# A change to a kernel

A Trainium2 kernel in raw Bass. Each change is traced through the code before it is run; then its result is given, and at the end why.

## The inputs

The reference program's inputs, by name, type and shape:

~~~text
x: float32 [4, 1024, 512]
cond_1024: float32 [4, 512]
mask_BxS_bf1: bool [4, 1024]
L0_cond_torus_dist: float32 [1, 1024, 1024]
L0_cond_ln1_g: float32 [512]
L0_cond_ln1_b: float32 [512]
L0_cond_Wqkv: float32 [512, 1536]
L0_cond_Wout: float32 [512, 512]
L0_cond_torus_scale: float32 [16]
L0_cond_ln2_g: float32 [512]
L0_cond_ln2_b: float32 [512]
L0_cond_W1: float32 [512, 2048]
L0_cond_b1: float32 [2048]
L0_cond_W2: float32 [2048, 512]
L0_cond_b2: float32 [512]
L0_cond_Wt: float32 [512, 1024]
L0_cond_bt: float32 [1024]
L1_cond_g1: float32 [512]
L1_cond_w_ada1: float32 [1024, 512]
L1_cond_b_ada1: float32 [1024]
L1_cond_w_qkv: float32 [1536, 512]
L1_cond_b_qkv: float32 [1536]
L1_cond_w_proj: float32 [512, 512]
L1_cond_b_proj: float32 [512]
L1_cond_g2: float32 [512]
L1_cond_w_ada2: float32 [1024, 512]
L1_cond_b_ada2: float32 [1024]
L1_cond_w_fc1: float32 [2048, 512]
L1_cond_b_fc1: float32 [2048]
L1_cond_w_fc2: float32 [512, 2048]
L1_cond_b_fc2: float32 [512]
~~~

## The kernel

This version passes the check below. Parts that the changes do not touch are left out, as marked.

~~~python
from contextlib import ExitStack
import concourse.bass as bass
from concourse import mybir
F32, F32R, BF16, U8 = mybir.dt.float32, mybir.dt.float32r, mybir.dt.bfloat16, mybir.dt.uint8
ACT, ALU, AX = mybir.ActivationFunctionType, mybir.AluOpType, mybir.AxisListType
P = 128
B, L, D, H, F = 4, 1024, 512, 16, 2048
HD = D // H
T = B * L
DC, FC, LT = D // P, F // P, L // P
BLK = 512
NBLK, TPB = T // BLK, BLK // P
NT = T // P
INV_SQRT_HD = float(HD) ** -0.5
LN_EPS, RMS_EPS, Q_EPS = 1e-5, 1e-6, 1e-5
# ... lines 16 to 20 left out
    def up(self, by=1):
        self.n += by
        return self.h, by
class Engine:
    def __init__(self, e, own):
        self.e, self.own, self.seen = e, own, {}
    def wait_ge(self, sem, value):
        value += sem.base
        if value > self.seen.get(sem, 0):
            self.e.wait_ge(sem.h, value)
            self.seen[sem] = value
    def settle(self):
        self.wait_ge(self.own, self.own.n - self.own.base)
class Ring:
    def __init__(self, bufs):
        self.bufs, self.n, self.freed, self.at = bufs, 0, [()] * len(bufs), {}
    def take(self, eng, key, *freed):
        k = self.n % len(self.bufs)
        self.n += 1
        for sem, value in self.freed[k]:
            eng.wait_ge(sem, value)
        self.freed[k] = freed
        self.at[key] = self.bufs[k]
        return self.bufs[k]
class Loads:
    def __init__(self, bufs, sems):
        self.bufs, self.sems, self.n, self.freed, self.at = bufs, sems, 0, [()] * len(bufs), {}
    def take(self, eng, key, n_dma, *freed):
        k = self.n % len(self.bufs)
        self.n += 1
        for sem, value in self.freed[k]:
            eng.wait_ge(sem, value)
        self.freed[k] = freed
        self.at[key] = self.bufs[k], self.sems[k], self.sems[k].n - self.sems[k].base + 16 * n_dma
        return self.bufs[k], self.sems[k]
    def ready(self, eng, key):
        buf, sem, value = self.at[key]
        eng.wait_ge(sem, value)
        return buf
class Stores:
    def __init__(self, bufs, sems, n_dma=1):
        self.bufs, self.sems, self.n_dma = bufs, sems, n_dma
    def room(self, eng, i):
        k, before = i % len(self.bufs), i // len(self.bufs)
        eng.wait_ge(self.sems[k], 16 * self.n_dma * before)
        return self.bufs[k]
    def of(self, i):
        k = i % len(self.bufs)
        return self.bufs[k], self.sems[k]
    def done(self, eng):
        for sem in self.sems:
# ... lines 72 to 81 left out
class Stage:
    def __init__(self, K, name):
        self.K, self.nc, self.name, self.sems, self.n = K, K.nc, name, [], 0
# ... lines 85 to 92 left out
    def sem(self):
        s = self.K.spare.pop(0) if self.K.spare else self.K.new_sem()
        s.base = s.n
        self.sems.append(s)
        return s
    def sb(self, name, shape, dt=F32):
        return self.ctx.enter_context(self.nc.sbuf_tensor(f"{name}", shape, dt))
    def ps(self, name, shape, dt=F32):
# ... lines 101 to 105 left out
    def loads(self, name, n, shape, dt=F32):
        return Loads([self.sb(f"{name}{i}", shape, dt) for i in range(n)], [self.sem() for _ in range(n)])
    def stores(self, name, n, shape, dt=F32, n_dma=1):
        return Stores([self.sb(f"{name}{i}", shape, dt) for i in range(n)], [self.sem() for _ in range(n)], n_dma)
# ... lines 110 to 112 left out
def stage_qkv0(K):
    nc, a, pe, dve, act, pool, sp = K.nc, K.a, K.pe, K.dve, K.act, K.pool, K.sp
    with Stage(K, "A") as S:
# ... lines 116 to 118 left out
        hT = S.sb("hT", [P, DC, BLK])
        hi = [S.sb(f"hThi{i}", [P, DC, BLK], F32R) for i in range(2)]
        lo = [S.sb(f"hTlo{i}", [P, DC, BLK], F32R) for i in range(2)]
# ... lines 122 to 132 left out
        s_whi, s_wlo = S.sem(), S.sem()
        s_var, s_pow, s_x, s_turned, s_hT, s_hi, s_lo = (S.sem() for _ in range(7))
        s_mm, s_qhi, s_qlo, s_v = (S.sem() for _ in range(4))
        x_rows = a["x"].rearrange("b l d -> (b l) d")
        N_CONST = 7
        def load_x(i):
            x, s = xs.take(sp, i, 1, (s_turned, DC * (i + 1)))
            nc.sync.dma_start(x[:], x_rows[i * BLK:(i + 1) * BLK, :].rearrange("(t p) d -> p t d", p=P)).then_inc(*s.up(16))
        def load_w(j):
            t, s = wtmp.take(sp, j, 1, (s_wlo, j + 1))
            nc.sync.dma_start(t[:], a["L0_cond_Wqkv"][:, j * D:(j + 1) * D].rearrange("(c p) n -> p c n", p=P)).then_inc(*s.up(16))
# ... lines 144 to 169 left out
        def turn(i):
            x = xs.at[i][0]
            pe.wait_ge(s_x, i + 1)
            for c in range(DC):
                ps = ps_r.take(pe, ("turned", i, c), (s_hT, DC * i + c + 1))
# ... lines 175 to 177 left out
        def tensor_program():
# ... lines 179 to 185 left out
            for i in range(NBLK):
                h, l = hi[i % 2], lo[i % 2]
                pe.wait_ge(s_lo, i + 1)
                for j in range(2 * DC + TPB):
                    if j == 6 and i + 1 < NBLK:
                        turn(i + 1)
                    if j < 2 * DC:
                        pe.wait_ge(s_wlo, j // DC + 1)
                        ps = ps_r.take(pe, ("mm", i, j), (s_qlo, 2 * DC * i + j + 1))
# ... lines 195 to 198 left out
                    else:
                        t = j - 2 * DC
                        pe.wait_ge(s_wlo, 3)
                        ps = ps_r.take(pe, ("mm", i, j), (s_v, TPB * i + t + 1))
# ... lines 203 to 214 left out
        def modulate(i):
# ... lines 216 to 218 left out
            for c in range(DC):
                act.wait_ge(s_turned, DC * i + c + 1)
                nc.scalar.activation(hT[:, c, :], ps_r.at["turned", i, c][:], ACT.Identity, bias=K.B0[:, c, b:b + 1],
                                     scale=K.G0[:, c, b:b + 1]).then_inc(*s_hT.up())
        def scalar_program():
# ... lines 224 to 229 left out
            for i in range(NBLK):
                for j in range(2 * DC):
# ... lines 232 to 235 left out
                    nc.scalar.activation(sg[:, 0, :], ps_r.at["mm", i, j][:], ACT.Copy,
                                         scale=-INV_SQRT_HD if j < DC else 1.0).then_inc(*s_qhi.up())
# ... lines 238 to 241 left out
        def stats(i):
            x = xs.ready(dve, i)
            st, mv, v = stat[i % 2], mean[i % 2], wk[i % 2][:, 0, :]
            for t in range(TPB):
                nc.vector.bn_stats(st[:, t, :], x[:, t, :]).then_inc(*dve.own.up())
            dve.settle()
            for t in range(TPB):
                nc.vector.bn_aggr(mv[:, t, :], st[:, t, :]).then_inc(*dve.own.up())
            dve.settle()
            nc.vector.tensor_scalar(v, mv[:, :, 1], 1.0, LN_EPS, ALU.mult, ALU.add).then_inc(*s_var.up())
        def normalise(i):
            x, mv = xs.at[i][0], mean[i % 2]
            v, r, t_ = (wk[i % 2][:, n, :] for n in range(3))
            dve.wait_ge(s_pow, i + 1)
            nc.vector.tensor_tensor(t_, r, r, ALU.mult).then_inc(*dve.own.up())
            dve.settle()
            nc.vector.tensor_tensor(t_, t_, v, ALU.mult).then_inc(*dve.own.up())
            dve.settle()
            nc.vector.tensor_scalar(t_, t_, -0.5, 1.5, ALU.mult, ALU.add).then_inc(*dve.own.up())
            dve.settle()
            nc.vector.tensor_tensor(r, r, t_, ALU.mult).then_inc(*dve.own.up())
            dve.settle()
            for t in range(TPB):
                op = nc.vector.tensor_scalar(x[:, t, :], x[:, t, :], mv[:, t, 0:1], wk[i % 2][:, 1, t:t + 1], ALU.subtract, ALU.mult)
            op.then_inc(*s_x.up())
        def low_half(i):
            dve.wait_ge(s_hi, i + 1)
            if i >= 2:
                dve.wait_ge(s_mm, (2 * DC + TPB) * (i - 1))
            nc.vector.tensor_tensor(lo[i % 2][:], hT[:], hi[i % 2][:], ALU.subtract).then_inc(*s_lo.up())
        def vector_program():
            dve.wait_ge(s_ident, 1)
            nc.vector.tensor_copy(K.identb[:], K.ident[:]).then_inc(*dve.own.up())
# ... lines 275 to 279 left out
            nc.vector.tensor_tensor(tp[:], pt[:], btT[:].unsqueeze(2).to_broadcast([P, 2 * DC, B]), ALU.add).then_inc(*dve.own.up())
            dve.settle()
            nc.vector.tensor_scalar(tp[:, 0:DC, :], tp[:, 0:DC, :], 1.0, None, ALU.add).then_inc(*dve.own.up())
# ... lines 283 to 286 left out
            nc.vector.tensor_tensor(K.B0[:], K.B0[:], tp[:, DC:, :], ALU.add).then_inc(*s_mod.up())
            nc.vector.tensor_scalar(K.cpad[:], mkr8[:], -NEG, NEG, ALU.mult, ALU.add).then_inc(*dve.own.up())
# ... lines 289 to 291 left out
            for i in range(NBLK):
                for j in range(2 * DC):
                    sg = qst.bufs[(2 * DC * i + j) % len(qst.bufs)]
                    dve.wait_ge(s_qhi, 2 * DC * i + j + 1)
                    nc.vector.scalar_tensor_tensor(sg[:, 1, :], ps_r.at["mm", i, j][:], -INV_SQRT_HD if j < DC else 1.0, sg[:, 0, :],
                                                   ALU.mult, ALU.subtract).then_inc(*s_qlo.up())
# ... lines 298 to 303 left out
        def gpsimd_program():
            nc.gpsimd.memset(K.ident[:], 0.0).then_inc(*pool.own.up())
# ... lines 306 to 311 left out
            for i in range(NBLK):
                pool.wait_ge(s_var, i + 1)
                nc.gpsimd.tensor_tensor(wk[i % 2][:, 1, :], wk[i % 2][:, 0, :], K.mhalf[:], ALU.pow).then_inc(*s_pow.up())
                pool.wait_ge(s_hT, DC * (i + 1))
                if i >= 2:
                    pool.wait_ge(s_mm, (2 * DC + TPB) * (i - 1))
                nc.gpsimd.tensor_scalar(hi[i % 2][:], hT[:], 1.0, 1.0, ALU.mult, ALU.mult).then_inc(*s_hi.up())
# ... lines 319 to 329 left out
def stage_attention(K, lay):
    nc, a, pe, dve, act, pool, sp = K.nc, K.a, K.pe, K.dve, K.act, K.pool, K.sp
    bias = lay == 0
# ... lines 333 to 335 left out
    with Stage(K, f"T{lay}") as S:
# ... lines 337 to 349 left out
        s_score, s_min, s_exp, s_turn, s_pv, s_ov, s_ovT, s_rec, s_out = (S.sem() for _ in range(9))
        s_cp_act, s_cp_dve = S.sem(), S.sem()
        if bias:
            dist = S.sb("dist", [P, LT, L])
            s_dist = [S.sem() for _ in range(LT)]
# ... lines 355 to 363 left out
        def load_pair(p):
# ... lines 365 to 370 left out
            for n, (qp, kp) in enumerate((("hi", "hi"), ("hi", "lo"), ("lo", "hi"))):
                rows = slice(n * HD, (n + 1) * HD)
                nc.sync.dma_start(qs[rows, :, :].bitcast(F32), part("q", qp)).then_inc(*s_q.up(16))
                nc.sync.dma_start(ks[rows, :, :].bitcast(F32), part("k", kp)).then_inc(*s_k.up(16))
# ... lines 375 to 379 left out
        def store_group(g):
# ... lines 381 to 383 left out
            nc.sync.dma_start(K.o_s[b * L:(b + 1) * L, h * HD:(h + GRP) * HD].rearrange("(t p) d -> p t d", p=P), buf[:]).then_inc(*s.up(16))
# ... lines 385 to 401 left out
        def score(s):
# ... lines 403 to 405 left out
            ps = sp_r.take(pe, s, (s_min, s + 1))
# ... lines 407 to 410 left out
        def turn_output(n):
            ps = pt_r.take(pe, ("out", n), (s_out, n + 1))
# ... lines 413 to 430 left out
        def turn(s):
            sn = sn_b[s % 5]
            pe.wait_ge(s_exp, s + 1)
            for g in range(2):
                ps = pt_r.take(pe, ("turn", s, g), copied(s, g))
                for i in range(HALF):
                    op = nc.tensor.transpose(ps[:, i, :], sn[:, (g * HALF + i) * P:(g * HALF + i + 1) * P], K.ident[:])
# ... lines 438 to 449 left out
        def copy_turned(s, g, engine):
# ... lines 451 to 456 left out
            dst, src = pT[n % 2][:, g * HALF:(g + 1) * HALF, t * P:(t + 1) * P], pt_r.at["turn", s, g][:]
            if engine is act:
                nc.scalar.activation(dst, src, ACT.Copy).then_inc(*s_cp_act.up())
            else:
                nc.vector.tensor_copy(dst, src).then_inc(*s_cp_dve.up())
        def exponential(s):
# ... lines 463 to 467 left out
            nc.scalar.activation(sn[:], sn[:], ACT.Exp, scale=-1.0, bias=mn[n % 3][:, t:t + 1],
                                 accum_out=sums[n % 5][:, t:t + 1]).then_inc(*s_exp.up())
        def scalar_program():
            for s in range(N_TILES + V_LAG + 1):
# ... lines 472 to 474 left out
                if n >= 0 and t == 0:
# ... lines 476 to 478 left out
                    nc.scalar.activation(ov[n % 2][:], po[:], ACT.Copy).then_inc(*s_ov.up())
# ... lines 480 to 482 left out
        def minimum(s):
# ... lines 484 to 491 left out
            if bias:
                dve.wait_ge(s_bias, s + 1)
                nc.vector.tensor_tensor_reduce(sn[:], sp_r.at[s][:], bt[s % 2][:], 1.0, 3.4e38, ALU.add, ALU.min, m).then_inc(*s_min.up())
            else:
                nc.vector.tensor_scalar(sn[:], sp_r.at[s][:], 1.0, None, ALU.mult, ALU.min, m).then_inc(*s_min.up())
        def output(n):
            b, h = divmod(n, H)
            buf = og.room(dve, n // GRP)
            two = QW // P
            sm, ps = sums[n % 5], pt_r.at["out", n]
            dve.wait_ge(s_rec, n + 1)
            dve.wait_ge(s_ovT, n + 1)
            hc = slice(h % GRP * HD, (h % GRP + 1) * HD)
            for i in range(two):
                op = nc.vector.tensor_tensor(buf[:].rearrange("p (g i) d -> p i g d", i=two)[:, i, :, hc],
                                             ps[:, i, :].rearrange("p (g d) -> p g d", d=HD),
# ... lines 508 to 524 left out
        def gpsimd_program():
            if not bias:
# ... lines 527 to 541 left out
def rstd_start(K, v, var, scale, eps, s_var):
    K.nc.vector.tensor_scalar(v, var, scale, eps, ALU.mult, ALU.add).then_inc(*s_var.up())
def rstd_pow(K, r, v, s_pow):
    K.nc.gpsimd.tensor_tensor(r, v, K.mhalf[:, 0:1], ALU.pow).then_inc(*s_pow.up())
def rstd_end(K, v, r, t):
    nc, dve = K.nc, K.dve
    nc.vector.tensor_scalar(t, r, r, v, ALU.mult, ALU.mult).then_inc(*dve.own.up())
    dve.settle()
    nc.vector.tensor_scalar(t, t, -0.5, 1.5, ALU.mult, ALU.add).then_inc(*dve.own.up())
    dve.settle()
    nc.vector.tensor_tensor(r, r, t, ALU.mult).then_inc(*dve.own.up())
    dve.settle()
SRC = {"qkv": "w_qkvT", "proj": "w_projT", "fc1": "w_fc1T", "fc2": "w_fc2T", "ada1": "w_ada1T", "ada2": "w_ada2T"}
SHAPE = {"qkv": (D, 3 * D), "proj": (D, D), "fc1": (D, F), "fc2": (F, D), "ada1": (D, 2 * D), "ada2": (D, 2 * D)}
TERN_ORDER = ((4, "ada1"), (5, "ada2"), (0, "qkv"), (1, "proj"), (2, "fc1"), (3, "fc2"))
CH = 2 * D
def pieces(n):
    rows, cols = SHAPE[n]
    wide = CH if cols % CH == 0 else D
    tall = CH // wide
    return [(slice(c * P, (c + tall) * P), slice(n0, n0 + wide), wide)
            for c in range(0, rows // P, tall) for n0 in range(0, cols, wide)]
N_MLP_W = F // 256
def stage_mlp0(K):
    nc, a, pe, dve, act, pool, sp = K.nc, K.a, K.pe, K.dve, K.act, K.pool, K.sp
    outer = ExitStack()
    with outer:
        sb = lambda name, shape, dt=F32: outer.enter_context(nc.sbuf_tensor(name, shape, dt))
        w1h, w1l = sb("w1h", [P, DC, F], F32R), sb("w1l", [P, DC, F], F32R)
        w2h, w2l = sb("w2h", [P, FC, D], F32R), sb("w2l", [P, FC, D], F32R)
        raw_b = [sb(f"wraw{i}", [P, 2 * D]) for i in range(2)]
        stage_outproj(K, w1h, w1l, w2h, w2l, raw_b)
        stage_fc0(K, w1h, w1l, w2h, w2l, raw_b)
def stage_outproj(K, w1h, w1l, w2h, w2l, raw_b):
    nc, a, pe, dve, act, pool, sp = K.nc, K.a, K.pe, K.dve, K.act, K.pool, K.sp
    with Stage(K, "C") as S:
# ... lines 578 to 595 stand in the diff
            pieces_w.append((a["L0_cond_W1"][:, cols], w1h[:, :, cols], w1l[:, :, cols], DC, 256))
            pieces_w.append((a["L0_cond_W2"][cols, :], w2h[:, 2 * j:2 * j + 2, :], w2l[:, 2 * j:2 * j + 2, :], 2, D))
        def load_w(j):
            src, _, _, kc, n = pieces_w[j]
            buf, s = raw.take(sp, j, 1, (s_wlo, j + 1))
            nc.sync.dma_start(buf[:].rearrange("p (c n) -> p c n", n=n), src.rearrange("(c p) n -> p c n", p=P)).then_inc(*s.up(16))
        def split_hi(j):
            _, hi_w, _, _, n = pieces_w[j]
            buf = raw.ready(act, j)
            nc.scalar.activation(hi_w, buf[:].rearrange("p (c n) -> p c n", n=n), ACT.Copy).then_inc(*s_whi.up())
        def split_lo(j):
# ... lines 607 to 637 stand in the diff
                        buf, sem = buf_r.of(i)
# ... lines 639 to 738 stand in the diff
        scalar_program()
        gpsimd_program()
def stage_fc0(K, w1h, w1l, w2h, w2l, raw_b):
    nc, a, pe, dve, act, pool, sp = K.nc, K.a, K.pe, K.dve, K.act, K.pool, K.sp
    LAG = 2
    with Stage(K, "M") as S:
        raw = Loads(raw_b, [S.sem() for _ in range(2)])
        b1T = S.sb("b1T", [P, FC])
        hi_l, lo_l = S.loads("mhi", 2, [P, DC, BLK], F32R), S.loads("mlo", 2, [P, DC, BLK], F32R)
        gf = [S.sb(f"gf{i}", [P, BLK]) for i in range(2)]
        gh = [S.sb(f"gh{i}", [P, BLK], F32R) for i in range(3)]
        gl = [S.sb(f"gl{i}", [P, BLK], F32R) for i in range(3)]
        bpb, xb2 = S.sb("bpb", [P, D]), S.sb("xb2", [P, D])
        s_bpb, s_xb, s_xbst = S.sem(), S.sem(), S.sem()
        x_l = S.loads("xM", 4, [P, D])
        tern = S.stores("tern", 2, [P, 2 * D], BF16)
        pf_r = S.ps_ring("pf", 3, [P, BLK])
        pacc = [S.ps(f"pacc{i}", [P, D]) for i in range(4)]
        misc = S.ps("pmisc", [P, D])
        asum, wsc = S.sb("asum", [P, 16]), S.sb("wsc", [P, 1])
        cn2, cm2, cs, ct2 = S.sb("cn2", [64, D]), S.sb("cm", [64, 1]), S.sb("cs", [B, 1]), S.sb("ct", [64, 2])
        cn, cm = cn2[0:B, :], cm2[0:B, :]
        half_rows = [slice(32 * half, 32 * half + B) for half in range(2)]
        cqT = S.sb("cqT", [P, DC, B], BF16)
        s_b1, s_cond, s_em, s_emst = S.sem(), S.sem(), S.sem(), S.sem()
        s_f1, s_gf, s_gh, s_gl, s_f2, s_x2, s_xst = (S.sem() for _ in range(7))
        s_asum, s_tot, s_totr, s_tern, s_raw, s_cn, s_cT, s_cq, s_ada, s_emb, s_embr = (S.sem() for _ in range(11))
        work = []
        for i, n in TERN_ORDER:
            work += [("sum", i, n, c, piece) for c, piece in enumerate(pieces(n))]
            work.append(("mean", i, n, 0, None))
            work += [("tern", i, n, c, piece) for c, piece in enumerate(pieces(n))]
            if n.startswith("ada"):
                work.append(("emb", i, n, 0, None))
        at = {}
        n_raw = n_tern = 0
        for kind, i, n, c, piece in work:
            if kind in ("sum", "tern"):
                at[kind, n, c] = n_raw
                n_raw += 1
            if kind == "tern":
                at["store", n, c] = n_tern
                n_tern += 1
        N_STEP = NBLK * FC
        def load_h2(i):
            cols = slice(i * BLK, (i + 1) * BLK)
            for r, half in ((hi_l, "hi"), (lo_l, "lo")):
                buf, s = r.take(sp, i, 1, (s_f1, FC * (i + 1)))
                nc.sync.dma_start(buf[:].bitcast(F32), K.h2_s[half][:, cols].rearrange("(c p) t -> p c t", p=P)).then_inc(*s.up(16))
        def sync_work(kind, i, n, c, piece):
            if kind == "emb":
                j = i - 4
                sp.wait_ge(s_emb, 2 * j + 2)
                for half, r in enumerate(half_rows):
# ... lines 793 to 799 left out
            rows, cols, wide = piece
            buf, s = raw.take(sp, (kind, n, c), 1, (s_raw, at[kind, n, c] + 1))
            nc.sync.dma_start(buf[:].rearrange("p (c n) -> p c n", n=wide), a[SRC[n]][rows, cols].rearrange("(c p) n -> p c n", p=P)).then_inc(*s.up(16))
        def load_ada_bias(name):
            for half, r in enumerate(half_rows):
                nc.sync.dma_start(cn2[r, :], a[name][half * D:(half + 1) * D].partition_broadcast(B)).then_inc(*s_em.up(16))
        def sync_store(kind, i, n, c, piece):
            if kind != "tern" or n.startswith("ada"):
                return
            rows, cols, wide = piece
            k = at["store", n, c]
            buf, s = tern.of(k)
            sp.wait_ge(s_tern, k + 1)
            nc.sync.dma_start(K.tern_s[n][rows, cols].rearrange("(c p) n -> p c n", p=P),
                              buf[:].rearrange("p (c n) -> p c n", n=wide)).then_inc(*s.up(16))
        def sync_program():
# ... lines 816 to 821 left out
            for u in range(N_STEP):
# ... lines 823 to 832 left out
                if f == 4:
                    for t in range(TPB):
                        rows = slice(i * BLK + t * P, i * BLK + (t + 1) * P)
                        x, s = x_l.take(sp, (i, t), 1, (s_xst, 16 * (TPB * i + t + 1)), (s_xb, TPB * i + t + 1))
                        nc.sync.dma_start(x[:], K.x1_s[rows, :]).then_inc(*s.up(16))
# ... lines 838 to 844 left out
        def store_x2(i):
            for t in range(TPB):
                rows = slice(i * BLK + t * P, i * BLK + (t + 1) * P)
# ... lines 848 to 850 left out
                nc.sync.dma_start(K.x2_s[rows, :], x_l.at[i, t][0][:]).then_inc(*s_xst.up(16))
                sp.wait_ge(s_xb, TPB * i + t + 1)
                nc.sync.dma_start(K.x2b_s[rows, :], xb2[:]).then_inc(*s_xbst.up(16))
        def fc1(u):
            i, f = divmod(u, FC)
            h, l = hi_l.ready(pe, i), lo_l.ready(pe, i)
            ps = pf_r.take(pe, u, (s_gf, u + 1))
            for n, (w, x) in enumerate(((w1h, h), (w1h, l), (w1l, h))):
                for d in range(DC):
                    op = nc.tensor.matmul(ps[:], w[:, d, f * P:(f + 1) * P], x[:, d, :], start=n + d == 0, stop=n == 2 and d == DC - 1)
            op.then_inc(*s_f1.up())
        def fc2(u):
# ... lines 863 to 865 left out
            for t in range(TPB):
                if f == 0:
                    pe.wait_ge(s_x2, TPB * (i - 1) + t + 1 if i else 0)
                for n, (x, w) in enumerate(((h, w2h), (h, w2l), (l, w2h))):
                    op = nc.tensor.matmul(pacc[t][:], x[:, t * P:(t + 1) * P], w[:, f, :], start=f == 0 and n == 0, stop=f == FC - 1 and n == 2)
                op.then_inc(*s_f2.up())
        def tensor_work(kind, i, n, c, piece):
            if kind == "mean":
                q = [m for _, m in TERN_ORDER].index(n)
                pe.wait_ge(s_asum, sum(len(pieces(m)) for _, m in TERN_ORDER[:q + 1]))
# ... lines 876 to 883 left out
            if kind == "tern" and n.startswith("ada"):
                k = at["store", n, c]
# ... lines 886 to 903 left out
        def scalar_program():
            act.wait_ge(s_b1, 16)
            for u in range(N_STEP):
# ... lines 907 to 910 left out
                nc.scalar.activation(gf[u % 2][:], pf_r.at[u][:], ACT.Gelu_apprx_tanh, bias=b1T[:, f:f + 1]).then_inc(*s_gf.up())
# ... lines 912 to 914 left out
                nc.scalar.activation(gh[u % 3][:], gf[u % 2][:], ACT.Copy).then_inc(*s_gh.up())
        def vector_work(kind, i, n, c, piece):
            q = [m for _, m in TERN_ORDER].index(n)
            if kind == "sum":
# ... lines 919 to 921 left out
                nc.vector.tensor_reduce(asum[:, c:c + 1], buf[:], AX.X, ALU.add, apply_absolute_value=True).then_inc(*s_asum.up())
                dve.wait_ge(s_asum, s_asum.n - s_asum.base)
                nc.vector.engine_nop().then_inc(*s_raw.up())
            elif kind == "mean":
                rows, cols = SHAPE[n]
                w = K.wmean[:, i:i + 1]
                dve.wait_ge(s_tot, q + 1)
                nc.vector.tensor_reduce(w, misc[:, 0:len(pieces(n))], AX.X, ALU.add).then_inc(*s_totr.up())
                dve.wait_ge(s_totr, q + 1)
                nc.vector.tensor_scalar(w, w, 1.0 / (rows * cols), Q_EPS, ALU.mult, ALU.max).then_inc(*dve.own.up())
# ... lines 932 to 934 left out
            elif kind == "tern":
                buf, k = raw.ready(dve, (kind, n, c)), at["store", n, c]
                nc.vector.tensor_scalar(buf[:], buf[:], wsc[:], ROUND, ALU.mult, ALU.add).then_inc(*dve.own.up())
                dve.settle()
                nc.vector.tensor_scalar(buf[:], buf[:], ROUND, 1.0, ALU.subtract, ALU.min).then_inc(*dve.own.up())
# ... lines 940 to 946 left out
                nc.vector.tensor_scalar(tern.of(k)[0][:], buf[:], -1.0, None, ALU.max).then_inc(*s_tern.up())
                dve.wait_ge(s_tern, k + 1)
                nc.vector.engine_nop().then_inc(*s_raw.up())
            else:
# ... lines 951 to 956 left out
                for half, r in enumerate(half_rows):
                    nc.vector.scalar_tensor_tensor(cn2[r, :], misc[r, :], ct2[r, j:j + 1], cn2[r, :],
                                                   ALU.mult, ALU.add).then_inc(*s_embr.up())
                    dve.wait_ge(s_embr, 2 * j + half + 1)
                    nc.vector.tensor_scalar(cn2[r, :], cn2[r, :], 1.0 if half == 0 else 0.0, None, ALU.add).then_inc(*s_emb.up())
# ... lines 962 to 967 left out
        def vector_program():
# ... lines 969 to 979 left out
            nc.vector.tensor_scalar(cn, cn, cs[:, 0:1], ROUND, ALU.mult, ALU.add).then_inc(*dve.own.up())
            dve.settle()
            nc.vector.tensor_scalar(cn, cn, ROUND, 127.0, ALU.subtract, ALU.min).then_inc(*s_cn.up())
            dve.wait_ge(s_cT, 1)
            nc.vector.tensor_copy(cqT[:], misc[:, 0:DC * B].rearrange("p (c b) -> p c b", b=B)).then_inc(*s_cq.up())
            for u in range(N_STEP + LAG):
                if u < N_STEP:
# ... lines 987 to 989 left out
                    nc.vector.tensor_tensor(gl[u % 3][:], gf[u % 2][:], gh[u % 3][:], ALU.subtract).then_inc(*s_gl.up())
                i, f = divmod(u - LAG, FC)
                if u >= LAG and f == FC - 1:
                    for t in range(TPB):
                        x = x_l.ready(dve, (i, t))
                        dve.wait_ge(s_f2, TPB * (u - LAG) + t + 1)
                        nc.vector.tensor_tensor(x[:], pacc[t][:], x[:], ALU.add).then_inc(*s_x2.up())
                    dve.wait_ge(s_bpb, 16)
                    for t in range(TPB):
# ... lines 999 to 1002 left out
                        nc.vector.tensor_tensor(xb2[:], x_l.at[i, t][0][:], bpb[:], ALU.add).then_inc(*s_xb.up())
# ... lines 1004 to 1009 left out
def load_ada(K, S, i, s_g, s_b):
# ... lines 1011 to 1016 left out
    def ready(b, s_G):
        K.pool.wait_ge(s_g, 16)
        K.pool.wait_ge(s_b[b], 32)
        nc.gpsimd.tensor_tensor(G[:, b, :], G[:, b, :], gg[:], ALU.mult).then_inc(*s_G.up())
# ... lines 1021 to 1028 left out
def stage_qkv1(K):
    nc, a, pe, dve, act, pool, sp = K.nc, K.a, K.pe, K.dve, K.act, K.pool, K.sp
    with Stage(K, "D") as S:
        wq = S.sb("wtqkv", [P, DC, 3 * D], BF16)
        bT, bqT, bvb = S.sb("bqkT", [P, 2 * DC]), S.sb("bqT", [P, DC]), S.sb("bvb", [P, D])
        x_l = S.loads("xD", 6, [P, D])
# ... lines 1035 to 1045 left out
        s_w, s_b, s_g, s_sq, s_var, s_pow, s_xn, s_xm, s_step, s_jk, s_xq, s_dq, s_dg = (S.sem() for _ in range(13))
        s_T, s_xT, s_bc, s_tb, s_mm, s_tm, s_qhi, s_qlo, s_v, s_G, s_bq = (S.sem() for _ in range(11))
        s_ada = [S.sem() for _ in range(B)]
        N_GRP = 2 * DC + TPB
        TAIL = 9
        def load_x(i):
            x, s = x_l.take(sp, i, 1, (s_xn, i + 1))
            nc.sync.dma_start(x[:], K.x2_s[i * P:(i + 1) * P, :]).then_inc(*s.up(16))
# ... lines 1054 to 1085 left out
        def turn(i):
            blk, t = divmod(i, TPB)
            ps = pt_r.take(pe, i, (s_xT, i + 1))
# ... lines 1089 to 1096 left out
        def tensor_program():
            pe.wait_ge(s_w, 16)
            for s in range(NT + TAIL):
                for i, j in groups(s):
                    x = xT[i % 3]
                    pe.wait_ge(s_xT, TPB * (i + 1))
                    if j < 2 * DC:
                        ps = ps_r.take(pe, (i, j), (s_tm, 2 * DC * i + j + 1))
                        for d in range(DC):
                            op = nc.tensor.matmul(ps[:], wq[:, d, j * P:(j + 1) * P], x[:, d, :], start=d == 0, stop=d == DC - 1)
                    else:
                        t = j - 2 * DC
                        ps = ps_r.take(pe, (i, j), (s_v, TPB * i + t + 1))
# ... lines 1110 to 1225 left out
def stage_mlp1(K):
    nc, a, pe, dve, act, pool, sp = K.nc, K.a, K.pe, K.dve, K.act, K.pool, K.sp
    with Stage(K, "F") as S:
# ... lines 1229 to 1231 left out
        o_l, x_l = S.loads("oF", 3, [P, D]), S.loads("xF", 4, [P, D])
# ... lines 1233 to 1243 left out
        hT = [S.sb(f"hTF{i}", [P, FC, P], BF16) for i in range(2)]
# ... lines 1245 to 1249 left out
        s_so, s_jo, s_oq, s_To, s_oT, s_pp, s_x3, s_sq, s_rs, s_xb, s_G = (S.sem() for _ in range(11))
        s_xg, s_sx, s_jx, s_rc, s_xq, s_Tx, s_xT, s_f1, s_ga, s_gb = (S.sem() for _ in range(10))
        s_sh, s_jh, s_hq, s_Th, s_hT, s_f2, s_y = (S.sem() for _ in range(7))
        out_rows = K.out.rearrange("b l d -> (b l) d")
        TAIL = 7
        def col(i, c):
            return sm[i % 12][:, c:c + 1]
        def load_tile(i):
            rows = slice(i * P, (i + 1) * P)
            o, s = o_l.take(sp, i, 1, (s_jo, i + 1))
            nc.sync.dma_start(o[:], K.o_s[rows, :]).then_inc(*s.up(16))
            x, s = x_l.take(sp, i, 1, (s_x3, i + 1))
            nc.sync.dma_start(x[:], K.x2b_s[rows, :]).then_inc(*s.up(16))
# ... lines 1263 to 1286 left out
        def turn_o(i):
            pe.wait_ge(s_oq, i + 1)
            if i >= 1:
                pe.wait_ge(s_oT, i)
            if i >= 2:
                pe.wait_ge(s_xT, i - 1)
            for c in range(DC):
                op = nc.tensor.transpose(px[:, c * P:(c + 1) * P], oq[i % 2][:, c * P:(c + 1) * P], K.identb[:])
            op.then_inc(*s_To.up())
        def project(i):
            pe.wait_ge(s_wp, 16)
            pe.wait_ge(s_oT, i + 1)
            if i >= 1:
                pe.wait_ge(s_x3, i)
            for d in range(DC):
                op = nc.tensor.matmul(pp[:], oT[i % 2][:, d, :], wp[:, d, :], start=d == 0, stop=d == DC - 1)
            op.then_inc(*s_pp.up())
# ... lines 1304 to 1324 left out
        def turn_h(i, g):
            pe.wait_ge(s_hq, i + 1)
            if 2 * i + g >= 1:
                pe.wait_ge(s_hT, 2 * i + g)
            for c in range(8):
                op = nc.tensor.transpose(ph[:, c * P:(c + 1) * P], hq[i % 2][:, (8 * g + c) * P:(8 * g + c + 1) * P], K.identb[:])
            op.then_inc(*s_Th.up())
# ... lines 1332 to 1427 left out
        def scale(i, dst, src, m):
# ... lines 1429 to 1436 left out
        def residual(i):
            x = x_l.ready(dve, i)
            dve.wait_ge(s_pp, i + 1)
            if i >= 4:
                dve.wait_ge(s_xb, i - 3)
                dve.wait_ge(s_sq, i - 3)
            dve.settle()
            nc.vector.scalar_tensor_tensor(x3[i % 4][:], pp[:], col(i, 2), x[:], ALU.mult, ALU.add).then_inc(*s_x3.up())
# ... lines 1445 to 1451 left out
        def normalise(i):
            dve.wait_ge(s_rs, i + 1)
            dve.wait_ge(s_xg, i + 1)
            nc.vector.scalar_tensor_tensor(xn[i % 3][:], xn[i % 3][:], col(i, 5), Sh[:, i * P // L, :], ALU.mult, ALU.add).then_inc(*dve.own.up())
# ... lines 1456 to 1526 left out
        def inverse_root(i):
            v, r, t = col(i, 4), col(i, 5), col(i, 6)
            pool.wait_ge(s_sq, i + 1)
            nc.gpsimd.tensor_scalar(v, col(i, 3), 1.0 / D, RMS_EPS, ALU.mult, ALU.add).then_inc(*pool.own.up())
            pool.settle()
            nc.gpsimd.tensor_tensor(r, v, K.mhalf[:, 0:1], ALU.pow).then_inc(*pool.own.up())
            pool.settle()
            nc.gpsimd.tensor_scalar(t, r, r, v, ALU.mult, ALU.mult).then_inc(*pool.own.up())
            pool.settle()
            nc.gpsimd.tensor_scalar(t, t, -0.5, 1.5, ALU.mult, ALU.add).then_inc(*pool.own.up())
            pool.settle()
            nc.gpsimd.tensor_tensor(r, r, t, ALU.mult).then_inc(*s_rs.up())
# ... lines 1539 to 1555 left out
        K = Kernel(nc, top, a, out)
        def scratch(name, shape, dt=F32):
            return nc.dram_tensor(name, shape, dt, kind="Internal").ap()
        K.qk_s = {(w, p): scratch(f"s_{w}{p}", (D, T)) for w in "qk" for p in ("hi", "lo")}
        K.v_s, K.o_s = scratch("s_v", (T, D)), scratch("s_o", (T, D))
        K.x1_s, K.x2_s, K.x2b_s = (scratch("s_" + n, (T, D)) for n in ("x1", "x2", "x2b"))
        K.h2_s = {p: scratch(f"s_h2{p}", (D, T)) for p in ("hi", "lo")}
        K.tern_s = {n: scratch("s_t" + n, SHAPE[n], BF16) for n in ("qkv", "proj", "fc1", "fc2")}
        K.emb_s = {i: scratch(f"s_emb{i}", (B, 2, D)) for i in (1, 2)}
        sb = lambda name, shape, dt=F32: top.enter_context(nc.sbuf_tensor(name, shape, dt))
        K.ident, K.identb, K.ones = sb("ident", [P, P]), sb("identb", [P, P], BF16), sb("ones", [P, P])
        K.G0, K.B0, K.ascale = sb("G0", [P, DC, B]), sb("B0", [P, DC, B]), sb("ascale", [P, H])
        K.cpad, K.mhalf = sb("cpad", [B, L], F32R), sb("mhalf", [P, TPB])
        K.round, K.wmean = sb("round", [P, 1]), sb("wmean", [P, 6])
# ... lines 1570 to 1596 left out
~~~

## The check

Each version is built for the chip and then run in the instruction-level simulator with its race detector on. The run must end, and the outputs must be finite and agree with the reference within bounds. A version can fail by a data race, a semaphore race, a deadlock, NaN or inf, wrong values, a read of memory that it has not written, or a refusal by the build. The simulator fills memory that was never written with NaN and refuses most reads of bytes that still belong to an earlier tile.

## Change 1, to the kernel above

~~~diff
--- before.py
+++ after.py
@@ -578,18 +578,19 @@
         raw = Loads(raw_b, [S.sem() for _ in range(2)])
         wo_hi, wo_lo = S.sb("wo_hi", [P, DC, D], F32R), S.sb("wo_lo", [P, DC, D], F32R)
         g2, b2, b2b = S.sb("ln2g", [P, DC]), S.sb("ln2b", [P, DC]), S.sb("b2b", [P, D])
-        o_l, x_l = S.loads("oC", 3, [P, D]), S.loads("xC", 4, [P, D])
+        o_l, x_l = S.loads("oC", 3, [P, D]), S.loads("xC", 5, [P, D])
         oh = [S.sb(f"oChi{i}", [P, DC, P], F32R) for i in range(2)]
         ol = [S.sb(f"oClo{i}", [P, DC, P], F32R) for i in range(2)]
         xb = S.stores("xbC", 2, [P, D])
         xh = [S.sb(f"xhC{i}", [P, D]) for i in range(2)]
-        st = [S.sb(f"statC{i}", [P, 12]) for i in range(4)]
+        st = [S.sb(f"statC{i}", [P, 12]) for i in range(8)]
         hT = [S.sb(f"hTC{i}", [P, DC, P]) for i in range(2)]
-        hi, lo = S.stores("hChi", 3, [P, DC, P], F32R), S.stores("hClo", 3, [P, DC, P], F32R)
+        hi, lo = S.stores("hChi", 3, [P, DC, P], F32R), S.stores("hClo", 2, [P, DC, P], F32R)
         po_r, pm_r, px_r = S.ps_ring("pCo", 2, [P, D]), S.ps_ring("pCm", 3, [P, D]), S.ps_ring("pCx", 2, [P, D])
         s_vec = S.sem()
         s_whi, s_wlo = S.sem(), S.sem()
-        s_To, s_oh, s_ol, s_mm, s_x, s_var, s_pow, s_xh, s_Tx, s_hT, s_hi, s_lo, s_xb = (S.sem() for _ in range(13))
+        s_To, s_oh, s_ol, s_mm, s_x, s_bn, s_ag, s_rs, s_xh, s_Tx, s_hT, s_hi, s_lo, s_xb = (S.sem() for _ in range(14))
+        TAIL = 9
         pieces_w = [(a["L0_cond_Wout"][c * P:(c + 2) * P, :], wo_hi[:, c:c + 2, :], wo_lo[:, c:c + 2, :], 2, D) for c in (0, 2)]
         for j in range(N_MLP_W):
             cols = slice(j * 256, (j + 1) * 256)
@@ -607,31 +608,36 @@
             _, hi_w, lo_w, _, n = pieces_w[j]
             dve.wait_ge(s_whi, j + 1)
             nc.vector.tensor_tensor(lo_w, raw.at[j][0][:].rearrange("p (c n) -> p c n", n=n), hi_w, ALU.subtract).then_inc(*s_wlo.up())
-        def load_tile(i):
-            rows = slice(i * P, (i + 1) * P)
+        def load_o(i):
             o, s = o_l.take(sp, i, 1, (s_To, i + 1))
-            nc.sync.dma_start(o[:], K.o_s[rows, :]).then_inc(*s.up(16))
+            nc.sync.dma_start(o[:], K.o_s[i * P:(i + 1) * P, :]).then_inc(*s.up(16))
+        def load_x(i):
             x, s = x_l.take(sp, i, 1, (s_xh, i + 1), (s_xb, i + 1))
-            nc.sync.dma_start(x[:], a["x"].rearrange("b l d -> (b l) d")[rows, :]).then_inc(*s.up(16))
+            nc.sync.dma_start(x[:], a["x"].rearrange("b l d -> (b l) d")[i * P:(i + 1) * P, :]).then_inc(*s.up(16))
         def sync_program():
             load_w(0)
-            load_tile(0)
+            load_o(0)
             load_w(1)
+            load_o(1)
+            load_x(0)
+            load_x(1)
             for dst, src in ((g2, a["L0_cond_ln2_g_cols"]), (b2, a["L0_cond_ln2_b_cols"]), (b2b, a["L0_cond_b2"].partition_broadcast(P))):
                 nc.sync.dma_start(dst[:], src).then_inc(*s_vec.up(16))
-            load_tile(1)
-            for s in range(NT + 4):
+            load_o(2)
+            for s in range(NT + TAIL):
+                if s % 2 == 0 and 2 + s // 2 < len(pieces_w):
+                    load_w(2 + s // 2)
+                if s + 3 < NT:
+                    load_o(s + 3)
                 if s + 2 < NT:
-                    load_tile(s + 2)
-                if 0 <= s - 2 < NT:
-                    i = s - 2
+                    load_x(s + 2)
+                if 0 <= s - 4 < NT:
+                    i = s - 4
                     sp.wait_ge(s_xb, i + 1)
                     buf, sem = xb.of(i)
                     nc.sync.dma_start(K.x1_s[i * P:(i + 1) * P, :], buf[:]).then_inc(*sem.up(16))
-                if s % 2 == 0 and 2 + s // 2 < len(pieces_w):
-                    load_w(2 + s // 2)
-                if 0 <= s - 4 < NT:
-                    i = s - 4
+                if 0 <= s - 8 < NT:
+                    i = s - 8
                     rows = slice(i * P, (i + 1) * P)
                     sp.wait_ge(s_lo, i + 1)
                     for buf_r, half in ((hi, "hi"), (lo, "lo")):
@@ -639,100 +645,124 @@
                         nc.sync.dma_start(K.h2_s[half][:, rows].rearrange("(c p) t -> p c t", p=P), buf[:].bitcast(F32)).then_inc(*sem.up(16))
             for r in (xb, hi, lo):
                 r.done(sp)
+        def turn_o(i):
+            ps, o = po_r.take(pe, i, (s_ol, i + 1)), o_l.ready(pe, i)
+            for c in range(DC):
+                op = nc.tensor.transpose(ps[:, c * P:(c + 1) * P], o[:, c * P:(c + 1) * P], K.ident[:])
+            op.then_inc(*s_To.up())
+        def project(i):
+            ps = pm_r.take(pe, i, (s_x, i + 1))
+            pe.wait_ge(s_ol, i + 1)
+            pe.wait_ge(s_wlo, 2)
+            for n, (x, w) in enumerate(((oh[i % 2], wo_hi), (oh[i % 2], wo_lo), (ol[i % 2], wo_hi))):
+                for d in range(DC):
+                    op = nc.tensor.matmul(ps[:], x[:, d, :], w[:, d, :], start=n + d == 0, stop=n == 2 and d == DC - 1)
+            op.then_inc(*s_mm.up())
+        def turn_h(i):
+            ps = px_r.take(pe, i, (s_hT, i + 1))
+            pe.wait_ge(s_xh, i + 1)
+            for c in range(DC):
+                op = nc.tensor.transpose(ps[:, c * P:(c + 1) * P], xh[i % 2][:, c * P:(c + 1) * P], K.ident[:])
+            op.then_inc(*s_Tx.up())
         def tensor_program():
-            for s in range(NT + 4):
+            for s in range(NT + TAIL):
+                if 0 <= s - 2 < NT:
+                    project(s - 2)
+                if 0 <= s - 5 < NT:
+                    turn_h(s - 5)
                 if s < NT:
-                    ps, o = po_r.take(pe, s, (s_ol, s + 1)), o_l.ready(pe, s)
-                    for c in range(DC):
-                        op = nc.tensor.transpose(ps[:, c * P:(c + 1) * P], o[:, c * P:(c + 1) * P], K.ident[:])
-                    op.then_inc(*s_To.up())
-                if 0 <= s - 1 < NT:
-                    i = s - 1
-                    ps = pm_r.take(pe, i, (s_x, i + 1))
-                    pe.wait_ge(s_ol, i + 1)
-                    pe.wait_ge(s_wlo, 2)
-                    for n, (x, w) in enumerate(((oh[i % 2], wo_hi), (oh[i % 2], wo_lo), (ol[i % 2], wo_hi))):
-                        for d in range(DC):
-                            op = nc.tensor.matmul(ps[:], x[:, d, :], w[:, d, :], start=n + d == 0, stop=n == 2 and d == DC - 1)
-                    op.then_inc(*s_mm.up())
-                if 0 <= s - 3 < NT:
-                    i = s - 3
-                    ps = px_r.take(pe, i, (s_hT, i + 1))
-                    pe.wait_ge(s_xh, i + 1)
-                    for c in range(DC):
-                        op = nc.tensor.transpose(ps[:, c * P:(c + 1) * P], xh[i % 2][:, c * P:(c + 1) * P], K.ident[:])
-                    op.then_inc(*s_Tx.up())
+                    turn_o(s)
+        def o_high(i):
+            act.wait_ge(s_To, i + 1)
+            if i >= 2:
+                act.wait_ge(s_mm, i - 1)
+            nc.scalar.activation(oh[i % 2][:], po_r.at[i][:].rearrange("p (c t) -> p c t", t=P), ACT.Copy).then_inc(*s_oh.up())
+        def affine(i):
+            act.wait_ge(s_vec, 48)
+            if i >= 2:
+                act.wait_ge(s_lo, i - 1)
+            act.wait_ge(s_Tx, i + 1)
+            for c in range(DC):
+                op = nc.scalar.activation(hT[i % 2][:, c, :], px_r.at[i][:, c * P:(c + 1) * P], ACT.Identity,
+                                          bias=b2[:, c:c + 1], scale=g2[:, c:c + 1])
+            op.then_inc(*s_hT.up())
+        def h_high(i):
+            buf = hi.room(act, i)
+            act.wait_ge(s_hT, i + 1)
+            nc.scalar.activation(buf[:], hT[i % 2][:], ACT.Copy).then_inc(*s_hi.up())
         def scalar_program():
             split_hi(0)
             split_hi(1)
-            for s in range(NT + 4):
+            for s in range(NT + TAIL):
+                if 0 <= s - 7 < NT:
+                    h_high(s - 7)
+                if 0 <= s - 6 < NT:
+                    affine(s - 6)
                 if s < NT:
-                    act.wait_ge(s_To, s + 1)
-                    if s >= 2:
-                        act.wait_ge(s_mm, s - 1)
-                    nc.scalar.activation(oh[s % 2][:], po_r.at[s][:].rearrange("p (c t) -> p c t", t=P), ACT.Copy).then_inc(*s_oh.up())
+                    o_high(s)
                 if s % 2 == 0 and 2 + s // 2 < len(pieces_w):
                     split_hi(2 + s // 2)
-                if 0 <= s - 3 < NT:
-                    i = s - 3
-                    act.wait_ge(s_vec, 48)
-                    if i >= 2:
-                        act.wait_ge(s_lo, i - 1)
-                    act.wait_ge(s_Tx, i + 1)
-                    for c in range(DC):
-                        op = nc.scalar.activation(hT[i % 2][:, c, :], px_r.at[i][:, c * P:(c + 1) * P], ACT.Identity,
-                                                  bias=b2[:, c:c + 1], scale=g2[:, c:c + 1])
-                    op.then_inc(*s_hT.up())
+        def o_low(i):
+            dve.wait_ge(s_oh, i + 1)
+            if i >= 2:
+                dve.wait_ge(s_mm, i - 1)
+            nc.vector.tensor_tensor(ol[i % 2][:], po_r.at[i][:].rearrange("p (c t) -> p c t", t=P), oh[i % 2][:],
+                                    ALU.subtract).then_inc(*s_ol.up())
+        def h_low(i):
+            buf = lo.room(dve, i)
+            dve.wait_ge(s_hi, i + 1)
+            nc.vector.tensor_tensor(buf[:], hT[i % 2][:], hi.of(i)[0][:], ALU.subtract).then_inc(*s_lo.up())
+        def residual(i):
+            x = x_l.ready(dve, i)
+            dve.wait_ge(s_mm, i + 1)
+            nc.vector.tensor_tensor(x[:], pm_r.at[i][:], x[:], ALU.add).then_inc(*s_x.up())
+        def normalise(i):
+            t = st[i % 8]
+            dve.wait_ge(s_rs, i + 1)
+            if i >= 2:
+                dve.wait_ge(s_Tx, i - 1)
+            nc.vector.tensor_scalar(xh[i % 2][:], x_l.at[i][0][:], t[:, 6:7], t[:, 9:10], ALU.subtract, ALU.mult).then_inc(*s_xh.up())
         def vector_program():
             split_lo(0)
             split_lo(1)
-            for s in range(NT + 4):
-                if s < NT:
-                    dve.wait_ge(s_oh, s + 1)
-                    if s >= 2:
-                        dve.wait_ge(s_mm, s - 1)
-                    nc.vector.tensor_tensor(ol[s % 2][:], po_r.at[s][:].rearrange("p (c t) -> p c t", t=P), oh[s % 2][:],
-                                            ALU.subtract).then_inc(*s_ol.up())
+            for s in range(NT + TAIL):
                 if 0 <= s - 2 < NT:
                     i = s - 2
-                    t = st[i % 4]
-                    dve.wait_ge(s_pow, i + 1)
-                    rstd_end(K, t[:, 8:9], t[:, 9:10], t[:, 10:11])
-                    if i >= 2:
-                        dve.wait_ge(s_Tx, i - 1)
-                    nc.vector.tensor_scalar(xh[i % 2][:], x_l.at[i][0][:], t[:, 6:7], t[:, 9:10], ALU.subtract, ALU.mult).then_inc(*s_xh.up())
+                    dve.wait_ge(s_x, i + 1)
+                    nc.vector.bn_stats(st[i % 8][:, 0:6], x_l.at[i][0][:]).then_inc(*s_bn.up())
+                if s < NT:
+                    o_low(s)
+                if 0 <= s - 2 < NT:
+                    i = s - 2
+                    dve.wait_ge(s_bn, i + 1)
+                    nc.vector.bn_aggr(st[i % 8][:, 6:8], st[i % 8][:, 0:6]).then_inc(*s_ag.up())
                 if s % 2 == 0 and 2 + s // 2 < len(pieces_w):
                     split_lo(2 + s // 2)
-                if 0 <= s - 4 < NT:
-                    i = s - 4
-                    low = lo.room(dve, i)
-                    dve.wait_ge(s_hi, i + 1)
-                    nc.vector.tensor_tensor(low[:], hT[i % 2][:], hi.of(i)[0][:], ALU.subtract).then_inc(*s_lo.up())
+                if 0 <= s - 6 < NT:
+                    h_low(s - 6)
                 if 0 <= s - 1 < NT:
-                    i = s - 1
-                    t, x = st[i % 4], x_l.ready(dve, i)
-                    dve.wait_ge(s_mm, i + 1)
-                    nc.vector.tensor_tensor(x[:], pm_r.at[i][:], x[:], ALU.add).then_inc(*s_x.up())
-                    dve.wait_ge(s_x, i + 1)
-                    nc.vector.bn_stats(t[:, 0:6], x[:]).then_inc(*dve.own.up())
-                    dve.settle()
-                    nc.vector.bn_aggr(t[:, 6:8], t[:, 0:6]).then_inc(*dve.own.up())
-                    dve.settle()
-                    rstd_start(K, t[:, 8:9], t[:, 7:8], 1.0, LN_EPS, s_var)
+                    residual(s - 1)
+                if 0 <= s - 3 < NT:
+                    normalise(s - 3)
+        def inverse_root(i):
+            t = st[i % 8]
+            v, r, w = t[:, 8:9], t[:, 9:10], t[:, 10:11]
+            pool.wait_ge(s_ag, i + 1)
+            nc.gpsimd.tensor_scalar(v, t[:, 7:8], 1.0, LN_EPS, ALU.mult, ALU.add).then_inc(*pool.own.up())
+            pool.settle()
+            nc.gpsimd.tensor_tensor(r, v, K.mhalf[:, 0:1], ALU.pow).then_inc(*pool.own.up())
+            pool.settle()
+            nc.gpsimd.tensor_scalar(w, r, r, v, ALU.mult, ALU.mult).then_inc(*pool.own.up())
+            pool.settle()
+            nc.gpsimd.tensor_scalar(w, w, -0.5, 1.5, ALU.mult, ALU.add).then_inc(*pool.own.up())
+            pool.settle()
+            nc.gpsimd.tensor_tensor(r, r, w, ALU.mult).then_inc(*s_rs.up())
         def gpsimd_program():
-            for s in range(NT + 4):
-                if 0 <= s - 1 < NT:
-                    i = s - 1
-                    pool.wait_ge(s_var, i + 1)
-                    rstd_pow(K, st[i % 4][:, 9:10], st[i % 4][:, 8:9], s_pow)
-                    pool.wait_ge(s_vec, 48)
-                    buf = xb.room(pool, i)
-                    nc.gpsimd.tensor_tensor(buf[:], x_l.at[i][0][:], b2b[:], ALU.add).then_inc(*s_xb.up())
-                if 0 <= s - 3 < NT:
-                    i = s - 3
-                    buf = hi.room(pool, i)
-                    pool.wait_ge(s_hT, i + 1)
-                    nc.gpsimd.tensor_scalar(buf[:], hT[i % 2][:], 1.0, 1.0, ALU.mult, ALU.mult).then_inc(*s_hi.up())
+            pool.wait_ge(s_vec, 48)
+            for i in range(NT):
+                inverse_root(i)
+                buf = xb.room(pool, i)
+                nc.gpsimd.tensor_tensor(buf[:], x_l.at[i][0][:], b2b[:], ALU.add).then_inc(*s_xb.up())
         sync_program()
         tensor_program()
         vector_program()
~~~

### Trace

1. Hunks in diff order.
   - Hunk 1, buffers: `xC` goes from 4 to 5 slots, `statC` from 4 to 8, and `hClo` from 3 to 2. `hChi` stays at 3. `s_var, s_pow` give way to `s_bn, s_ag, s_rs`, and `TAIL = 9` is new.
   - Hunk 2, sync queue: `load_tile` is split into `load_o` and `load_x`. In each trip `load_w` comes first, then `load_o(s + 3)`, `load_x(s + 2)`, the x1 store of tile s-4, and the h2 stores of tile s-8.
   - Hunk 3, tensor queue: per trip `project(s-2)`, `turn_h(s-5)`, `turn_o(s)`, over rings `po_r` 2, `pm_r` 3, `px_r` 2.
   - Hunk 3, scalar queue: `h_high(s-7)` (moved here from GpSimd), `affine(s-6)`, `o_high(s)`, `split_hi`.
   - Hunk 3, vector queue: `bn_stats(s-2)`, `o_low(s)`, `bn_aggr(s-2)`, `split_lo`, `h_low(s-6)`, `residual(s-1)`, `normalise(s-3)`.
   - Hunk 3, GpSimd: `inverse_root(i)` with five small operations, then the `xb` add.

2. Space in hunk 1. `xC` adds 2048 bytes per partition, `hClo` returns 2048, and `statC` adds 4 × 48 = 192. The printed buffers sum as follows.
   - MLP weights: 4 × 32768 = 131072. `wraw`: 8192. `wo`: 16384. `g2`/`b2`: 32. `b2b`: 2048.
   - `oC` 6144, `xC` 10240, `oh`/`ol` 8192, `xb` 4096, `xh` 4096, `st` 384, `hT` 4096, `hi` 6144, `lo` 4096.
   - Stage total: 205216. The printed top-level tensors are 512+256+512+64+64+64+4096+16+4+24 = 5612.
   - Sum: 210828, against 212992 (208 KiB; the Trainium skill gives about 208 KiB usable per partition after the DMA scratch).
   Any other top-level tensors would be in left-out lines 1570 to 1596. The printed sum fits, with about 2,000 bytes left, and the growth is only 192.

3. PSUM. Seven `[P, D]` fp32 tiles of 2048 bytes take seven banks. `po_r.at[i]` is read by ScalarE, then by VectorE only after `dve.wait_ge(s_oh, i + 1)`. `turn_o(i+2)` waits for `s_ol` at i+1. `pm_r` is released by `s_x` and `px_r` by `s_hT`. No two engines meet in one bank.

4. Statistics. Does GpSimd read `t[:, 7:8]` before it is written? `bn_stats` waits `s_x` at i+1, `bn_aggr` waits `s_bn`, and `inverse_root` waits `s_ag`. Each later GpSimd step follows `pool.settle()`. `normalise` waits `s_rs`. Slot i%8 is next written by `bn_stats(i+8)` at vector trip i+10, after `normalise(i)` at trip i+3 on the same queue; that normalise waited `s_rs`, so GpSimd had finished with the slot. The later `bn_stats` also waits `s_x` at i+9, whose increments come after that point. All operands are in SBUF, which GpSimd may access. Closed.

5. `h_high` on ScalarE. It writes F32R from `hT` after `act.wait_ge(s_hT, i + 1)`. `h_low` waits `s_hi`, and `affine(i+2)` waits `s_lo` at i+1, so `hT` is not overwritten under a reader. The slot of `hi` is guarded by `hi.room`, and that store waits `s_lo`, hence follows `h_low`'s read. Closed.

6. Progress of the weight loads. `load_w(4)` at sync trip 4 waits `s_wlo` at 3, from `split_lo(2)` at vector trip 0. `load_w(9)` at sync trip 14 waits `s_wlo` at 8, from `split_lo(7)` at vector trip 10. These reach back far enough by themselves.

7. Does the sync queue ever wait on a vector operation that itself waits on a later sync item? `load_x(s+2)` uses a five-slot ring. For tile n it waits on what tile n-5 registered: `(s_xh, n-4), (s_xb, n-4)`. With n = s+2 that is `s_xh` at s-2, which is `normalise(s-3)`, executed at vector trip s. So sync trip s waits for the end of vector trip s. At s = 3, `load_x(5)` waits `s_xh` at 1, from `normalise(0)` at vector trip 3.

   What vector trip s needs from sync: `o_low(s)` needs `load_o(s)`, issued at sync trip s-3. `residual(s-1)` needs `load_x(s-1)`, also trip s-3. `xb.room` on GpSimd for tile i needs the x1 store of i-2, issued at trip i+2, and `xb` of tile s-3 (also waited by `load_x`) therefore needs trip s-1. All of these are earlier trips.

8. The remaining need is `h_low(s-6)`, with `buf = lo.room(dve, i)`. `room` takes `k, before = i % len(self.bufs), i // len(self.bufs)` and waits for `16 * self.n_dma * before`. With two buffers, tile i waits for the store of tile i-2. With i = s-6, that is tile s-8. The h2 store of tile s-8 is issued at sync trip s (`if 0 <= s - 8 < NT`), after `load_x(s + 2)` in the same trip.

9. By hand at s = 8.
   - Vector trip 8: `bn_stats(6)`, `o_low(8)`, `bn_aggr(6)`, `split_lo(6)`, then `h_low(2)`. `lo.room(dve, 2)` gives k = 0, before = 1, a wait for `lo.sems[0]` ≥ 16. Only the low-half store of tile 0 adds that 16. `residual(7)` and `normalise(5)` stand behind this wait.
   - Sync trip 8: `load_w(6)` waits `s_wlo` at 5 (`split_lo(4)`, vector trip 4). `load_o(11)` waits `s_To` at 9 (`turn_o(8)`, which needs `s_ol` at 7). Both can pass. `load_x(10)` takes slot 10 % 5 = 0, last taken by tile 5, so it waits `s_xh` ≥ 6. The sixth increment is `normalise(5)`.
   - The store of tile 0 stands behind `load_x(10)` in the sync queue.

10. Can either side get past? Is tile 0's store issued at any earlier place? The only h2 store is under `s - 8`, so s = 8 is its first trip. Does `seen` skip the vector wait? `room(0)` and `room(1)` ask for 0, so the demand for 16 is new and is emitted. Is there another increment of `s_xh`? Only `normalise` increments it, and after vector trip 7 it has reached tile 4, value 5. Do queues allow overtaking? Each wait is placed on its issuing queue in program order; the Trainium skill gives VectorE as strict FIFO and says DMA semaphore waits happen on the issuing sequencer before dispatch. So the cycle holds: `h_low(2)` → store of tile 0 → `load_x(10)` → `normalise(5)` → `h_low(2)`.

11. For scale, a third `hClo` slot would make `h_low(s-6)` depend on tile s-9's store, issued at sync trip s-1; the fault therefore arises from the two-slot `lo` together with the sync order.

12. Weighing. Memory hazards on the new paths close by named semaphores, and the printed space total fits. The circular wait at trip 8 needs no particular timing and is met on every schedule, before any output is complete. The forecast is a hang.

Verdict before the run: it deadlocks (chance of passing: 3 in 100).

### Result

The version deadlocked.

~~~text
DeadlockException: Deadlock detected!
simulate(): machine quiescent with 33 timeline(s) still parked — deadlock:
  core 0 I-18953: parked on SemWait { wait: SyncWait { sync_type: semaphore, id: 133, ant_name: Some("s34"), wait_mode: sem_ge_imm, wait_value: Some(54), wait_reg: None }, receive_overhead_ns: 0 }
  core 0 I-19420: parked on SemWait { wait: SyncWait { sync_type: semaphore, id: 133, ant_name: Some("s34"), wait_mode: sem_ge_imm, wait_value: Some(54), wait_reg: None }, receive_overhead_ns: 29 }
  core 0 I-20113: parked on SemWait { wait: SyncWait { sync_type: semaphore, id: 120, ant_name: Some("s21"), wait_mode: sem_ge_imm, wait_value: Some(1041), wait_reg: None }, receive_overhead_ns: 11 }
  core 0 I-20600: parked on SemWait { wait: SyncWait { sync_type: semaphore, id: 117, ant_name: Some("s18"), wait_mode: sem_ge_imm, wait_value: Some(529), wait_reg: None }, receive_overhead_ns: 4 }
[cut]
~~~

## Trying a fix

Steps 9 and 10 found this cycle. Both `s34` waits for 54 likely are `s_xh` at 6 above an unprinted base of 48: `load_x(10)` and `turn_h(5)`. The list is cut. The tile s-8 stores must precede `load_x(s + 2)`; reordering keeps `hClo` at two slots.

~~~diff
--- before.py
+++ after.py
@@ -630,6 +630,4 @@
                 if s + 3 < NT:
                     load_o(s + 3)
-                if s + 2 < NT:
-                    load_x(s + 2)
                 if 0 <= s - 4 < NT:
                     i = s - 4
@@ -644,4 +642,6 @@
                         buf, sem = buf_r.of(i)
                         nc.sync.dma_start(K.h2_s[half][:, rows].rearrange("(c p) t -> p c t", p=P), buf[:].bitcast(F32)).then_inc(*sem.up(16))
+                if s + 2 < NT:
+                    load_x(s + 2)
             for r in (xb, hi, lo):
                 r.done(sp)
~~~

The store of tile s-8 needs only `h_low(s-8)`, from vector trip s-2, so it issues before the load that waits for `normalise(s-3)`. The x1 store moved ahead needs `s_xb` of tile s-4, also earlier. `load_x(s + 2)` still precedes its use by `residual` at vector trip s+3. Buffers and counts stay unchanged. The remaining risk is a race or wrong value that the early hang hid; tracing the printed semaphores found none. Chance of passing: 91 in 100.

The patched version passed the check.

The pass confirms the cycle is cured, in the simulator only; the patched version was not run on a chip. "must precede `load_x(s + 2)`" holds for these `xC` and `hClo` ring sizes and this order of the vector queue; step 11's third slot would break the cycle too, but it was not tried, and its 2048 bytes would bring the printed sum to 212876, at the limit of about 208 KiB, so it may not fit. The load's own `s_xh` and `s_xb` waits already reach past those of the stores now ahead of it. Only its place in the queue is given up. The `s34` reading stays unproven.

## Why change 1 failed

The deciding rule is that a wait holds everything behind it on its queue. The Trainium skill puts DMA waits on the issuing sequencer and calls VectorE strict FIFO, so a chip would hang too (not run). Before the change, three `hClo` slots made `h_low` of tile s-4 need only tile s-7's store, from sync trip s-3, and `normalise` preceded it.

The trace in hindsight. The forecast was right, and steps 8 to 10 decided it. The list in steps 7 and 8 is not complete: on even trips `split_lo(2 + s // 2)` also needs `load_w(2 + s // 2)` of the same sync trip. That load is issued before `load_x(s + 2)`, so it adds no cycle. The 210828-byte sum recounts as stated. Step 2 left top-level tensors in left-out lines open; both runs got past the build, which answers that for this check.

To carry over. When a store ring is shortened, a pipeline is re-staggered or a queue is reordered, compare the trip in which each slot's freeing store is issued with the trip that needs the slot, including any wait queued ahead of that store that is met only by work behind the waiter, such as a load's wait for its own slot.
